# A change to a kernel

A Trainium2 kernel in raw Bass. Each change is traced through the code before it is run; then its result is given, and at the end why.

## The inputs

From the reference program:

~~~python
kernel_name = 'mk_xattn_ffn_d1_seqx_r8_7d802f'
~~~

The reference program's inputs, by name, type and shape:

~~~text
x: float32 [8, 56, 128]
ctx_768: float32 [8, 1500, 96]
L0_xattn_Wq: float32 [128, 512]
L0_xattn_Wk: float32 [96, 512]
L0_xattn_Wv: float32 [96, 512]
L0_xattn_Wout: float32 [512, 128]
L0_xattn_bout: float32 [128]
L0_ffn_clip_x: float32 [1]
L0_ffn_clip_down: float32 [1]
L0_ffn_w_gate: float32 [352, 128]
L0_ffn_w_up: float32 [352, 128]
L0_ffn_w_down: float32 [128, 352]
~~~

## The kernel

This version passes the check below. Parts that the changes do not touch are left out, as marked.

~~~python
import concourse.bass as bass
from concourse import mybir
from contextlib import ExitStack
F32 = mybir.dt.float32
F32R = mybir.dt.float32r
BF16 = mybir.dt.bfloat16
ACT = mybir.ActivationFunctionType
ALU = mybir.AluOpType
AX = mybir.AxisListType
B, S, D = 8, 56, 128
M, C = 1500, 96
H, DH = 8, 64
F = 352
KT = 125
T = M // KT
HQ = H * S
G = 4
GQ = HQ // G
MC = 500
NM = M // MC
CHUNKS = G * NM
PAIRS = B // 2
# ... lines 23 to 31 stand in the diff
SCALE = DH ** -0.5
EPS = 1e-5
QMAX = 127.0
# ... lines 35 to 40 stand in the diff
    with stack:
        def sb(name, shape, dt=F32):
            return stack.enter_context(nc.sbuf_tensor(name, shape, dt))
        def ps(name, cols=512, dt=F32):
            return stack.enter_context(nc.psum_tensor(name, [128, cols], dt))
        def sem(name):
            return stack.enter_context(nc.semaphore(name))
# ... lines 48 to 52 left out
        wvo = sb("wvo", [C, H, D])
        bout = sb("bout", [TOK, D])
        clips = sb("clips", [128, 2])
        sig127 = sb("sig127", [128, 2])
        x_in = sb("x_in", [TOK, PAIRS, D])
        xb = sb("xb", [TOK, PAIRS, D])
# ... lines 59 to 63 left out
        minus_half = sb("minus_half", [TOK, PAIRS])
        xn = sb("xn", [TOK, PAIRS, D])
        xnT = sb("xnT", [D, ALLTOK])
        x1_now = sb("x1_now", [TOK, D])
        x1 = sb("x1", [TOK, PAIRS, D])
# ... lines 69 to 83 stand in the diff
        e_hi = sb("e_hi", [KT, RING, HQ], F32R)
        e_lo = sb("e_lo", [KT, RING, HQ], F32R)
        den_t = sb("den_t", [32, HQ])
        inv_t = sb("inv_t", [C, HQ // 32])
# ... lines 88 to 118 left out
        p_s = [ps(f"p_s{i}") for i in range(2)]
        p_m = ps("p_m", NM * 512)
        p_o = [ps(f"p_o{i}") for i in range(2)]
        p_x = ps("p_x")
        p_mb = [p_m[:, 512 * i:512 * i + 512] for i in range(NM)]
        q_banks = [p_s[0], p_s[1], p_o[0], p_o[1]]
        g_banks = [p_s[0], p_s[1], p_x]
        u_banks = p_mb
        xh_banks = [p_o[0], p_s[1]]
        y_banks = [p_o[0], p_o[1]]
# ... lines 129 to 135 stand in the diff
            w_step w_step2 w_quantised wT_made wT_copied
            xhT_made x1T_made x1T_copied xmax3_step xmax_step xmax_spread xscale_made x_raised x_quantised
            gate_made up_made up2_made silu_made h_made last_h_made h_step hmax_ready hmax_spread hs_made
            h_step2 h_raised h_quantised y_made y_step out_stored""".split()
        sems = {n: sem(n) for n in names}
# ... lines 141 to 192 stand in the diff
        @block.gpsimd
        def _(pool):
            pool.memset(ident[:, :], 0.0).then_inc(s.ident_made, 1)
            pool.wait_ge(s.ident_made, 1)
            pool.memset(minus_half[:, :], -0.5).then_inc(s.consts_made, 1)
            pool.wait_ge(s.consts_made, 1)
            pool.affine_select(out=ident[:, :], in_=ident[:, :], compare_op=ALU.not_equal, fill=1.0,
                               base=0, pattern=[[-1, 128]], channel_multiplier=1).then_inc(s.ident_made, 1)
# ... lines 201 to 239 stand in the diff
            pool.wait_ge(s.up2_made, 1)
            for cols in HALVES:
                pool.tensor_tensor(hh[0:96, 2, cols], silu[0:96, 2, cols], up2[:, cols], ALU.mult)\
                    .then_inc(s.last_h_made, 1)
        @block.scalar
        def _(act):
# ... lines 246 to 253 left out
            for k in range(2):
                act.wait_ge(s.wqk_made, k + 1)
                act.activation(wqk[:, 4 * k:4 * k + 4, :],
                               p_mb[k][:, 0:4 * C].rearrange("p (h c) -> p h c", c=C), ACT.Copy)\
                    .then_inc(s.wqk_copied, 1)
                if k == 0:
                    act.wait_ge(s.xnT_made, 1)
# ... lines 261 to 268 stand in the diff
                act.activation(e_full[0:C, 0, g * GQ:(g + 1) * GQ], q_banks[g][0:C, 0:GQ], ACT.Copy)\
                    .then_inc(s.first_q_full_made, 1)
            act.wait_ge(s.bias_loaded, 48)
# ... lines 272 to 278 stand in the diff
                if h == H - DVE_HEADS - 1:
                    row_copy(0, slice(0, 3 * GQ))
# ... lines 281 to 324 stand in the diff
                if k < 2:
                    act.activation(dst, src[:, 0:F], ACT.Copy).then_inc(s.wT_copied, 1)
                else:
                    act.activation(dst[:, 0:2, :], src[:, 0:2 * D].rearrange("p (f n) -> p f n", n=D), ACT.Copy)
                    act.activation(dst[0:96, 2, :], src[0:96, 2 * D:3 * D], ACT.Copy).then_inc(s.wT_copied, 1)
            act.activation(warm[:, :], sig127[0:1, :], ACT.Silu)
            act.wait_ge(s.x1T_made, 1)
            act.activation(x1T[:, :], p_s[0][:, 0:ALLTOK], ACT.Copy).then_inc(s.x1T_copied, 1)
# ... lines 333 to 341 left out
            for f, (f0, fn) in enumerate(FT):
                act.wait_ge(s.gate_made, f + 1)
                act.activation(silu[0:fn, f, :], g_banks[f][0:fn, 0:ALLTOK], ACT.Silu,
                               scale=xscale[0:fn, f:f + 1]).then_inc(s.silu_made, 1)
# ... lines 346 to 354 left out
        def _(dve):
# ... lines 356 to 362 left out
            for p in range(PAIRS):
                last = dve.bn_stats(stats[:, p, :], x_in[:, p, :])
            last.then_inc(s.ln_step, 1)
            dve.wait_ge(s.ln_step, 1)
            for p in range(PAIRS):
                last = dve.bn_aggr(mv[:, p, :], stats[:, p, :])
            last.then_inc(s.ln_step, 1)
            dve.wait_ge(s.ln_step, 2)
            dve.tensor_scalar(veps[:, :], mv[:, :, 1], EPS, None, ALU.add).then_inc(s.ln_step, 1)
# ... lines 372 to 416 stand in the diff
                    dve.wait_ge(s.pv_done, T * b + T)
                    dve.transpose(den_t[:, :], p_o[par][C:128, 0:HQ]).then_inc(s.norm_step, 1)
                elif step == 1:
                    dve.wait_ge(s.norm_step, done + 1)
                    dve.reciprocal(inv_t[0:32, :], den_t[:, :].rearrange("p (k j) -> p k j", j=32)[:, :, 0])\
                        .then_inc(s.norm_step, 1)
                elif step == 2:
                    dve.wait_ge(s.norm_step, done + 2)
                    dve.tensor_copy(inv_t[32:64, :], inv_t[0:32, :]).then_inc(s.norm_step, 1)
                    dve.tensor_copy(inv_t[64:96, :], inv_t[0:32, :]).then_inc(s.norm_step, 1)
                elif step == 3:
                    dve.wait_ge(s.norm_step, done + 4)
                    dve.transpose(inv[:, :], inv_t[:, :].unsqueeze(2).to_broadcast([C, HQ // 32, 32]))\
                        .then_inc(s.norm_step, 1)
                else:
                    dve.wait_ge(s.norm_step, done + 5)
                    dve.tensor_tensor(attn[:, :, par, :], p_o[par][0:C, 0:HQ].rearrange("p (h i) -> p h i", i=S),
                                      inv[:, :].rearrange("p (h i) -> p h i", i=S), ALU.mult)\
                        .then_inc(s.attn_made, 1)
            def normalise_last():
                step = norm_half
# ... lines 438 to 454 left out
                def scale(k, cols, blocks, heads):
# ... lines 456 to 459 left out
                dve.wait_ge(s.pv_done, T * B)
# ... lines 461 to 469 left out
                scale(*halves[1])
            def residual(p, step, last=False):
# ... lines 472 to 478 stand in the diff
                    dve.bn_stats(stats2[:, :], x1_now[:, :]).then_inc(s.ln2_step, 1)
# ... lines 480 to 487 stand in the diff
                else:
                    dve.wait_ge(s.ln2_step, 5 * p + 2)
                    dve.tensor_scalar(veps2[:, :], mv2[:, 1:2], EPS, None, ALU.add).then_inc(s.veps2_made, 1)
            def layernorm2(p):
                dve.tensor_scalar(x1_now[:, :], x1_now[:, :], mv2[:, 0:1], None, ALU.subtract)\
                    .then_inc(s.x_centred, 1)
# ... lines 494 to 501 stand in the diff
                    dve.reduce_max(wmax[:, k:k + 2], w[:, 0:2, :], AX.X, apply_absolute_value=True)
                    dve.reduce_max(wmax[0:96, k + 2:k + 3], w[0:96, 2, :], AX.X, apply_absolute_value=True)
                dve.reduce_max(wmax[:, 6:7], wd[:, :], AX.X, apply_absolute_value=True).then_inc(s.w_step, 1)
                dve.wait_ge(s.w_step, 2)
                dve.tensor_scalar(wscale[:, :], wmax[:, :], 1.0 / QMAX, None, ALU.mult).then_inc(s.w_step, 1)
                dve.wait_ge(s.w_step, 3)
                dve.reciprocal(winv[:, :], wscale[:, :]).then_inc(s.w_step, 1)
# ... lines 509 to 512 left out
                for w, q, r, cols in jobs:
                    dve.tensor_scalar(wt1[0:w.shape[0], cols], w, r, ROUND, ALU.mult, ALU.add).then_inc(s.w_step, 1)
                for n, (w, q, r, cols) in enumerate(jobs):
                    fn = w.shape[0]
                    dve.wait_ge(s.w_step, 5 + n)
                    dve.tensor_scalar(wt2[0:fn, cols], wt1[0:fn, cols], ROUND, QMAX, ALU.subtract, ALU.min)\
                        .then_inc(s.w_step2, 1)
                for n, (w, q, r, cols) in enumerate(jobs):
# ... lines 521 to 532 stand in the diff
                    dve.wait_ge(s.clip_exp, 1)
# ... lines 534 to 558 stand in the diff
            normalise_last()
            for step in range(4):
                residual(PAIRS - 1, step, last=True)
            dve.wait_ge(s.ln2_step, 5 * PAIRS - 3)
            dve.tensor_scalar(x1_now[:, :], x1_now[:, :], mv2[:, 0:1], None, ALU.subtract).then_inc(s.xmax_step, 1)
            dve.wait_ge(s.xmax_step, 2)
            dve.reduce_max(xmax1[:, :], x1_now[:, :], AX.X, apply_absolute_value=True).then_inc(s.xmax_step, 1)
            dve.wait_ge(s.pow2_made, PAIRS)
            newton(dve, rstd2[:, :], nt2[:, :], veps2[:, :], s.ln2_step, 5 * (PAIRS - 1) + 2)
            dve.tensor_scalar(xmax[:, 3:4], xmax1[:, :], rstd2[:, :], -0.5, ALU.mult, ALU.mult).then_inc(s.xmax_step, 1)
            dve.tensor_scalar(xh[:, PAIRS - 1, :], x1_now[:, :], rstd2[:, :], -0.5, ALU.mult, ALU.mult)\
                .then_inc(s.xh_made, 1)
            dve.wait_ge(s.xmax_spread, 1)
            dve.reduce_max(xs[:, 0:1], p_mb[0][:, 0:2 * TOK], AX.X).then_inc(s.xmax_step, 1)
# ... lines 573 to 604 left out
            for k, cols in enumerate(HALVES):
                dve.wait_ge(s.last_h_made, k + 1)
                last = largest(2 + k, 2, cols)
# ... lines 608 to 639 left out
        def _(pe):
# ... lines 641 to 647 left out
            for h in range(H):
                last = pe.matmul(p_mb[h // 4][:, (h % 4) * C:(h % 4 + 1) * C], wqT[:, h, :], wkT[:, h, :],
                                 start=True, stop=True)
                if h % 4 == 3:
                    last.then_inc(s.wqk_made, 1)
                if h == 3:
# ... lines 654 to 706 stand in the diff
                last.then_inc(s.projected, 1)
            def project_last(p):
                for h in range(H):
                    pe.wait_ge(s.last_attn_made, 1 + h // 4)
                    last = pe.matmul(p_x[0:TOK, 0:D], attn[:, h, :, :].rearrange("c b i -> c (b i)"), wvo[:, h, :],
                                     start=(h == 0), stop=(h == H - 1))
                last.then_inc(s.projected, 1)
            def weights_vo(k):
                if k == 0:
                    pe.wait_ge(s.vo_loaded, 32)
                else:
                    pe.wait_ge(s.wvo_copied, k)
                for j in range(4):
                    last = pe.matmul(p_x[0:C, j * D:(j + 1) * D], wvT[:, 4 * k + j, :], wout[:, 4 * k + j, :],
                                     start=True, stop=True)
                last.then_inc(s.wvo_made, 1)
            def transpose_weights(k):
                o = p_mb[k].bitcast(BF16)
                for f, (f0, fn) in enumerate(FT):
                    if k < 2:
                        last = pe.transpose(o[:, f0:f0 + fn], (wg_q, wu_q)[k][0:fn, f, :], ident16[0:fn, 0:fn])
                    else:
                        last = pe.transpose(o[0:fn, f * D:(f + 1) * D], wd_q[:, f0:f0 + fn], ident16[:, :])
                last.then_inc(s.wT_made, 1)
# ... lines 731 to 742 left out
            for h in range(H):
                if h % 4 == 0:
                    pe.wait_ge(s.wqk_copied, h // 4 + 1)
                last = pe.matmul(q_banks[h // 2][0:C, (h % 2) * S:(h % 2 + 1) * S], wqk[:, h, :],
                                 xnT[:, 0:S], start=True, stop=True)
                if h % 2:
                    last.then_inc(s.first_q_made, 1)
            for p in range(1, PAIRS):
                pe.wait_ge(s.xn_made, p + 1)
                last = pe.transpose(p_x[:, p * TOK:(p + 1) * TOK], xn[:, p, :], ident[0:TOK, 0:TOK])
            last.then_inc(s.xnT_made, 1)
# ... lines 754 to 760 stand in the diff
                    if g == G - 1 and k == 1:
                        pe.wait_ge(s.max_made, G - 1)
                        for i in range(G - 1):
# ... lines 764 to 799 stand in the diff
                pe.transpose(xh_banks[p // 2][:, p * TOK:(p + 1) * TOK], xh[:, p, :], ident[0:TOK, 0:TOK])
                pe.transpose(p_s[0][:, p * TOK:(p + 1) * TOK], x1[:, p, :], ident[0:TOK, 0:TOK])
# ... lines 802 to 811 left out
            pe.wait_ge(s.xh_made, PAIRS)
# ... lines 813 to 830 left out
            for f, (f0, fn) in enumerate(FT):
                pe.wait_ge(s.h_quantised, f + 1)
                for k, cols in enumerate(HALVES):
                    last = pe.matmul(y_banks[k][:, 0:ALLTOK // 2], wdT[0:fn, f, :], hq[0:fn, f, cols],
                                     start=(f == 0), stop=(f == 2))
                    if f == 2:
                        last.then_inc(s.y_made, 1)
def newton(dve, r, t, v, step, n):
    dve.tensor_tensor(t, r, r, ALU.mult).then_inc(step, 1)
    dve.wait_ge(step, n + 1)
    dve.tensor_tensor(t, t, v, ALU.mult).then_inc(step, 1)
    dve.wait_ge(step, n + 2)
    dve.scalar_tensor_tensor(r, t, 3.0, r, ALU.subtract, ALU.mult).then_inc(step, 1)
    dve.wait_ge(step, n + 3)
def kernel(x, ctx_768, L0_xattn_Wq, L0_xattn_Wk, L0_xattn_Wv, L0_xattn_Wout, L0_xattn_bout,
# ... lines 846 to 849 left out
    a = {k: np.asarray(v) for k, v in locals().items() if k not in ("np", "bacc", "run_bass_kernel_spmd")}
    ctx = a["ctx_768"]
# ... lines 852 to 858 stand in the diff
        "wout_d": a["L0_xattn_Wout"].reshape(H, DH, D).transpose(1, 0, 2),
        "bout_d": np.broadcast_to(a["L0_xattn_bout"][None], (TOK, D)),
# ... lines 861 to 872 left out
~~~

## The check

Each version is built for the chip and then run in the instruction-level simulator with its race detector on. The run must end, and the outputs must be finite and agree with the reference within bounds. A version can fail by a data race, a semaphore race, a deadlock, NaN or inf, wrong values, a read of memory that it has not written, or a refusal by the build. The simulator fills memory that was never written with NaN and refuses most reads of bytes that still belong to an earlier tile.

## Change 1, to the kernel above

~~~diff
--- before.py
+++ after.py
@@ -23,9 +23,11 @@
 TOK = 2 * S
 ALLTOK = B * S
 LAG = 3
-CTX_STEPS = (4, 6, 7, 9)
-CHUNK_PLAN = (0, 2, 1, 2, 1, 2, 1, 2, 1)
-FIRST_CHUNK_PLAN = (0, 0, 2, 2, 1, 2, 2, 1, 2)
+NATIVE = (2, 5, 8, 11)
+SPLIT = tuple(t for t in range(T) if t not in NATIVE)
+NS, NN = len(SPLIT), len(NATIVE)
+HALF_S = NS // 2
+FIRST_CHUNK_PLAN = (0, 1, 1, 1, 1, 1, 1, 2, 2, 2)
 FIRST_QUERY_PLAN = (1, 2, 2, 3)
 DVE_HEADS = 2
 RING = 4
@@ -35,6 +37,16 @@
 ROUND = 1.5 * 2.0 ** 23
 HALVES = [slice(0, ALLTOK // 2), slice(ALLTOK // 2, ALLTOK)]
 FT = [(0, 128), (128, 128), (256, 96)]
+def chunks_at(b, t):
+    if t >= T - 2:
+        return [(b + 2, t - (T - 2))] if b + 2 < B else []
+    if b + 1 >= B:
+        return []
+    if b == 0:
+        return [(1, c) for c in range(sum(FIRST_CHUNK_PLAN[:t]), sum(FIRST_CHUNK_PLAN[:t + 1]))]
+    return [(b + 1, t + 2)]
+def splits_before(n):
+    return NS * (n // T) + sum(t < n % T for t in SPLIT)
 def program(nc, x_d, ctxT_d, ctx_d, wqT_d, wkT_d, wvT_d, wout_d, bout_d, clipx_d, clipd_d,
             wg_d, wu_d, wd_d, out_d):
     stack = ExitStack()
@@ -69,15 +81,15 @@
         xh = sb("xh", [TOK, PAIRS, D])
         stats2, mv2 = sb("stats2", [TOK, 6]), sb("mv2", [TOK, 2])
         veps2, rstd2, nt2 = sb("veps2", [TOK, 1]), sb("rstd2", [TOK, 1]), sb("nt2", [TOK, 1])
-        q_hi = sb("q_hi", [C, B, HQ], F32R)
+        q_hi = sb("q_hi", [C + 1, B, HQ], F32R)
         q_lo = sb("q_lo", [C, B, HQ], F32R)
-        q_now = [sb(f"q_now{p}", [C + 1, HQ], F32R) for p in range(2)]
         ctxT_in = [sb(f"ctxT_in{p}", [C, M]) for p in range(2)]
-        ctxT_hi = [sb(f"ctxT_hi{p}", [C + 1, M], F32R) for p in range(2)]
+        ctxT_hi = [sb(f"ctxT_hi{p}", [C + 1, M], F32R) for p in range(3)]
         ctxT_lo = [sb(f"ctxT_lo{p}", [C, M], F32R) for p in range(2)]
-        ctx_in = [sb(f"ctx_in{p}", [KT, T, C]) for p in range(2)]
-        ctx_hi = [sb(f"ctx_hi{p}", [KT, T, D], F32R) for p in range(2)]
-        ctx_lo = [sb(f"ctx_lo{p}", [KT, T, C], F32R) for p in range(2)]
+        ctx_in = [sb(f"ctx_in{p}", [KT, NS, C]) for p in range(2)]
+        ctx_hi = [sb(f"ctx_hi{p}", [KT, NS, D], F32R) for p in range(2)]
+        ctx_lo = [sb(f"ctx_lo{p}", [KT, NS, C], F32R) for p in range(2)]
+        ctx_nat = [sb(f"ctx_nat{p}", [KT, NN, D]) for p in range(2)]
         chunk_max = sb("chunk_max", [GQ, G, NM])
         maxima = [sb(f"maxima{p}", [GQ, G]) for p in range(2)]
         e_full = sb("e_full", [KT, RING, HQ])
@@ -129,7 +141,7 @@
         names = """
             x_loaded qk_loaded vo_loaded bias_loaded ffn_loaded filler_made warm_made ident_made consts_made ones_made
             ln_step pow_made xn_made xnT_made xnT_copied wqk_made wqk_copied wvo_made wvo_copied clip_exp clip_step
-            first_q_made q_copied first_q_full_made first_q_lo_made q_made q_hi_made q_full_made q_lo_made
+            first_q_made first_q_hi_made first_q_full_made first_q_lo_made q_made q_hi_made q_full_made q_lo_made
             last_q_lo_made row_made ctxT_hi_made ctxT_lo_made ctx_hi_made ctx_lo_made
             max_scored chunk_max_made max_made scored exp_made lo_made pv_done norm_step attn_made last_attn_made
             projected x1_made x1_kept ln2_step veps2_made pow2_made x_centred xh_made
@@ -141,52 +153,56 @@
         s = type("Sems", (), sems)
         ctxT_loaded = [sem(f"ctxT_loaded{p}") for p in range(2)]
         ctx_loaded = [sem(f"ctx_loaded{p}") for p in range(2)]
+        nat_loaded = [sem(f"nat_loaded{p}") for p in range(2)]
         norm_half = [sem(f"norm_half{k}") for k in range(2)]
         max_moved = [sem(f"max_moved{p}") for p in range(2)]
         block = stack.enter_context(nc.Block())
-        def batches(eng, batch):
-            batch(0, 0, 0, True, False)
-            with eng.Fori(1, PAIRS) as i:
-                batch(2 * i - 1, 1, i - 1, False, False)
-                batch(2 * i, 0, i, False, False)
-            batch(B - 1, 1, PAIRS - 1, False, True)
+        def key_piece(k):
+            return slice(k * MC, (k + 1) * MC)
         @block.sync
         def _(sp):
-            def load_ctx(b, par, half):
-                sp.dma_start(ctxT_in[par][:, :], ctxT_d[bass.ds(b, 1), :, :].rearrange("o c m -> (o c) m"))\
-                    .then_inc(ctxT_loaded[par], 16)
-                sp.dma_start(ctx_in[par][:, :, :].rearrange("k t c -> k (t c)"),
-                             ctx_d[bass.ds(b, 1), :, :].rearrange("o k n -> (o k) n"))\
-                    .then_inc(ctx_loaded[par], 16)
-            def move_max(b, par):
-                for g in range(G):
-                    sp.wait_ge(s.max_made, G * b + g + 1)
-                    sp.dma_start(q_now[par][C:C + 1, g * GQ:(g + 1) * GQ].bitcast(F32),
-                                 maxima[par][:, g:g + 1]).then_inc(max_moved[par], 16)
+            def load_ctxT(b):
+                sp.dma_start(ctxT_in[b % 2][:, :], ctxT_d[b, :, :]).then_inc(ctxT_loaded[b % 2], 16)
+            def load_ctx(b):
+                sp.dma_start(ctx_in[b % 2][:, :, :].rearrange("k t c -> k (t c)"), ctx_d[b, :, 0:NS * C])\
+                    .then_inc(ctx_loaded[b % 2], 16)
+            def load_nat(b):
+                sp.dma_start(ctx_nat[b % 2][:, :, 0:C],
+                             ctx_d[b, :, NS * C:T * C].rearrange("k (t c) -> k t c", c=C)).then_inc(nat_loaded[b % 2], 16)
+            def move_max(b, g):
+                sp.wait_ge(s.max_made, G * b + g + 1)
+                sp.dma_start(q_hi[C:C + 1, b, g * GQ:(g + 1) * GQ].bitcast(F32),
+                             maxima[b % 2][:, g:g + 1]).then_inc(max_moved[b % 2], 16)
             sp.dma_start(x_in[:, :, :], x_d).then_inc(s.x_loaded, 16)
             sp.dma_start(wqT[:, :, :], wqT_d).then_inc(s.qk_loaded, 16)
-            load_ctx(0, 0, 0)
+            load_ctxT(0)
             sp.wait_ge(s.qk_loaded, 32)
-            load_ctx(1, 1, 0)
+            load_ctxT(1)
+            load_ctx(0)
+            load_nat(0)
+            load_ctx(1)
+            load_nat(1)
             sp.dma_start(wg[:, 0:2, :], wg_d[0:256, :].rearrange("(t p) h -> p t h", p=128)).then_inc(s.ffn_loaded, 16)
             sp.dma_start(wg[0:96, 2, :], wg_d[256:F, :]).then_inc(s.ffn_loaded, 16)
             sp.dma_start(wu[:, 0:2, :], wu_d[0:256, :].rearrange("(t p) h -> p t h", p=128)).then_inc(s.ffn_loaded, 16)
             sp.dma_start(wu[0:96, 2, :], wu_d[256:F, :]).then_inc(s.ffn_loaded, 16)
             sp.dma_start(wd[:, :], wd_d).then_inc(s.ffn_loaded, 16)
-            def load_second_next(b, par, half):
-                sp.wait_ge(s.ctxT_lo_made, b + 1)
-                sp.wait_ge(s.ctx_lo_made, b + 1)
-                load_ctx(b + 2, par, half)
-            load_second_next(0, 0, 0)
-            move_max(1, 1)
-            with sp.Fori(1, PAIRS - 1) as i:
-                load_second_next(2 * i - 1, 1, i)
-                move_max(2 * i, 0)
-                load_second_next(2 * i, 0, i)
-                move_max(2 * i + 1, 1)
-            load_second_next(B - 3, 1, 0)
-            move_max(B - 2, 0)
-            move_max(B - 1, 1)
+            sp.wait_ge(s.ctxT_lo_made, NM)
+            load_ctxT(2)
+            sp.wait_ge(s.ctx_lo_made, 2)
+            load_ctx(2)
+            for b in range(B - 1):
+                move_max(b + 1, 0)
+                if b:
+                    sp.wait_ge(s.pv_done, T * b)
+                    load_nat(b + 1)
+                for g in range(1, G):
+                    move_max(b + 1, g)
+                if b + 3 < B:
+                    sp.wait_ge(s.ctxT_lo_made, NM * (b + 2))
+                    load_ctxT(b + 3)
+                    sp.wait_ge(s.ctx_lo_made, 2 * (b + 2))
+                    load_ctx(b + 3)
             sp.wait_ge(s.y_step, 2)
             sp.dma_start(out_d[:, HALVES[0]], y[:, HALVES[0]]).then_inc(s.out_stored, 16)
             sp.wait_ge(s.out_stored, 32)
@@ -201,39 +217,45 @@
             pool.wait_ge(s.ident_made, 2)
             pool.tensor_copy(ident16[:, :], ident[:, :]).then_inc(s.ident_made, 1)
             pool.wait_ge(s.ident_made, 3)
-            def ones(p):
-                pool.memset(ctxT_hi[p][C:C + 1, :].bitcast(F32), -1.0).then_inc(s.ones_made, 1)
-                pool.wait_ge(s.ones_made, 2 * p + 1)
-                pool.memset(ctx_hi[p][:, :, C:D].bitcast(F32), 1.0).then_inc(s.ones_made, 1)
-                pool.wait_ge(s.ones_made, 2 * p + 2)
-            ones(0)
+            pool.memset(ctxT_hi[0][C:C + 1, :].bitcast(F32), -1.0).then_inc(s.ones_made, 1)
+            pool.wait_ge(s.ones_made, 1)
+            pool.memset(ctx_hi[0][:, :, C:D].bitcast(F32), 1.0).then_inc(s.ones_made, 1)
+            pool.wait_ge(s.ones_made, 2)
+            pool.memset(ctx_nat[0][:, :, C:D], 1.0).then_inc(s.ones_made, 1)
+            pool.wait_ge(s.ones_made, 3)
             pool.wait_ge(s.ln_step, 3)
             pool.tensor_tensor(rstd[:, :], veps[:, :], minus_half[:, :], ALU.pow).then_inc(s.pow_made, 1)
             pool.wait_ge(s.pow_made, 1)
-            ones(1)
-            pool.wait_ge(s.ctxT_hi_made, 1)
+            pool.memset(ctxT_hi[1][C:C + 1, :].bitcast(F32), -1.0).then_inc(s.ones_made, 1)
+            pool.wait_ge(s.ones_made, 4)
+            pool.memset(ctx_hi[1][:, :, C:D].bitcast(F32), 1.0).then_inc(s.ones_made, 1)
+            pool.wait_ge(s.ones_made, 5)
+            pool.memset(ctx_nat[1][:, :, C:D], 1.0).then_inc(s.ones_made, 1)
+            pool.wait_ge(s.ones_made, 6)
+            pool.memset(ctxT_hi[2][C:C + 1, :].bitcast(F32), -1.0).then_inc(s.ones_made, 1)
+            pool.wait_ge(s.ones_made, 7)
+            pool.wait_ge(s.ctxT_hi_made, NM)
             pool.tensor_tensor(ctxT_lo[0][:, :], ctxT_in[0][:, :], ctxT_hi[0][0:C, :], ALU.subtract)\
-                .then_inc(s.ctxT_lo_made, 1)
+                .then_inc(s.ctxT_lo_made, NM)
             pool.wait_ge(s.first_q_full_made, G)
-            pool.tensor_tensor(q_lo[:, 0, :], e_full[0:C, 0, :], q_now[0][0:C, :], ALU.subtract)\
+            pool.tensor_tensor(q_lo[:, 0, :], e_full[0:C, 0, :], q_hi[0:C, 0, :], ALU.subtract)\
                 .then_inc(s.first_q_lo_made, 1)
             for h in range(H - DVE_HEADS):
                 pool.wait_ge(s.q_full_made, h + 1)
                 pool.tensor_tensor(q_lo[:, 1:B, h * S:(h + 1) * S],
                                    q_full[h].rearrange("p (b i) -> p b i", i=S),
-                                   q_hi[:, 1:B, h * S:(h + 1) * S], ALU.subtract).then_inc(s.q_lo_made, 1)
-            def batch(b, par, half, first, last):
-                for t in range(T):
-                    n = T * b + t
-                    k = t % RING
+                                   q_hi[0:C, 1:B, h * S:(h + 1) * S], ALU.subtract).then_inc(s.q_lo_made, 1)
+            for n in range(T * B):
+                b, t = divmod(n, T)
+                if t in SPLIT:
+                    k = n % RING
                     pool.wait_ge(s.exp_made, 2 * n + 2)
                     pool.tensor_tensor(e_lo[:, k, :], e_full[:, k, :], e_hi[:, k, :], ALU.subtract)\
                         .then_inc(s.lo_made, 1)
-                    if not first and not last and par == 0 and t == 8:
-                        pool.wait_ge(s.veps2_made, half)
-                        pool.tensor_tensor(rstd2[:, :], veps2[:, :], minus_half[:, 0:1], ALU.pow)\
-                            .then_inc(s.pow2_made, 1)
-            batches(pool, batch)
+                if b % 2 and b >= 3 and t == 1:
+                    pool.wait_ge(s.veps2_made, (b - 1) // 2)
+                    pool.tensor_tensor(rstd2[:, :], veps2[:, :], minus_half[:, 0:1], ALU.pow)\
+                        .then_inc(s.pow2_made, 1)
             pool.wait_ge(s.veps2_made, PAIRS)
             pool.tensor_tensor(rstd2[:, :], veps2[:, :], minus_half[:, 0:1], ALU.pow).then_inc(s.pow2_made, 1)
             pool.wait_ge(s.silu_made, 3)
@@ -261,8 +283,8 @@
                     act.activation(xnT[:, 0:TOK], p_mb[2][:, 0:TOK], ACT.Copy, scale=-0.5).then_inc(s.xnT_copied, 1)
             for g in range(G):
                 act.wait_ge(s.first_q_made, g + 1)
-                act.activation(q_now[0][0:C, g * GQ:(g + 1) * GQ], q_banks[g][0:C, 0:GQ], ACT.Copy)\
-                    .then_inc(s.q_copied, 1)
+                act.activation(q_hi[0:C, 0, g * GQ:(g + 1) * GQ], q_banks[g][0:C, 0:GQ], ACT.Copy)\
+                    .then_inc(s.first_q_hi_made, 1)
             act.wait_ge(s.xnT_made, 2)
             act.activation(xnT[:, TOK:ALLTOK], p_x[:, TOK:ALLTOK], ACT.Copy, scale=-0.5).then_inc(s.xnT_copied, 1)
             for g in range(G):
@@ -272,7 +294,7 @@
             act.activation(sig127[:, :], clips[:, :], ACT.Exp, scale=-1.0).then_inc(s.clip_exp, 1)
             def row_copy(k, cols):
                 act.wait_ge(s.row_made, k + 1)
-                act.activation(q_now[0][C:C + 1, cols], p_x[C:C + 1, cols], ACT.Copy)\
+                act.activation(q_hi[C:C + 1, 0, cols], p_x[C:C + 1, cols], ACT.Copy)\
                     .then_inc(max_moved[0], 8 * G)
             for h in range(H):
                 q_psum = q_banks[h % 4][0:C, S:ALLTOK]
@@ -281,44 +303,49 @@
                 if h == H - DVE_HEADS:
                     row_copy(1, slice(3 * GQ, HQ))
                 act.wait_ge(s.q_made, h + 1)
-                act.activation(q_hi[:, 1:B, h * S:(h + 1) * S], q_psum.rearrange("p (b i) -> p b i", i=S), ACT.Copy)\
+                act.activation(q_hi[0:C, 1:B, h * S:(h + 1) * S], q_psum.rearrange("p (b i) -> p b i", i=S), ACT.Copy)\
                     .then_inc(s.q_hi_made, 1)
                 if h < H - DVE_HEADS:
                     act.activation(q_full[h], q_psum, ACT.Copy).then_inc(s.q_full_made, 1)
-            act.wait_ge(s.q_hi_made, H)
-            def copy_q(b, par):
-                act.activation(q_now[par][0:C, :], q_hi[:, bass.ds(b, 1), :].rearrange("c o n -> c (o n)"),
-                               ACT.Copy).then_inc(s.q_copied, 1)
-            def split_ctx_hi(b, par, half, part):
-                if part == 0:
-                    act.wait_ge(ctx_loaded[par], 16 * half + 16)
-                tiles = slice(part * 3, part * 3 + 3)
-                act.activation(ctx_hi[par][:, tiles, 0:C], ctx_in[par][:, tiles, :], ACT.Copy)\
+            def split_ctxT_hi(b, k):
+                if k == 0:
+                    act.wait_ge(ctxT_loaded[b % 2], 16 * (b // 2 + 1))
+                    if b >= 3:
+                        act.wait_ge(s.scored, T * (b - 2))
+                act.activation(ctxT_hi[b % 3][0:C, key_piece(k)], ctxT_in[b % 2][:, key_piece(k)], ACT.Copy)\
+                    .then_inc(s.ctxT_hi_made, 1)
+            def split_ctx_hi(b, k):
+                if k == 0:
+                    act.wait_ge(ctx_loaded[b % 2], 16 * (b // 2 + 1))
+                    if b >= 2:
+                        act.wait_ge(s.pv_done, T * (b - 1))
+                tiles = slice(k * HALF_S, (k + 1) * HALF_S)
+                act.activation(ctx_hi[b % 2][:, tiles, 0:C], ctx_in[b % 2][:, tiles, :], ACT.Copy)\
                     .then_inc(s.ctx_hi_made, 1)
-            def batch(b, par, half, first, last):
-                if not last and not first:
-                    copy_q(b + 1, 1 - par)
-                for t in range(T):
-                    n = T * b + t
-                    k = t % RING
-                    if first and t == 1:
-                        copy_q(b + 1, 1 - par)
-                    if first and t in (2, 6):
-                        part = t // 4
-                        act.wait_ge(s.wvo_made, part + 1)
-                        act.activation(wvo[:, 4 * part:4 * part + 4, :],
-                                       p_x[0:C, 0:4 * D].rearrange("p (h c) -> p h c", c=D), ACT.Copy)\
-                            .then_inc(s.wvo_copied, 1)
-                    if not last and t in CTX_STEPS:
-                        split_ctx_hi(b + 1, 1 - par, half + par, CTX_STEPS.index(t))
-                    act.wait_ge(s.scored, n + 1)
-                    if not (first and t < RING):
-                        act.wait_ge(s.pv_done, n - RING + 1)
-                    act.activation(e_hi[:, k, :], p_s[t % 2][0:KT, 0:HQ], ACT.Exp, scale=SCALE)\
+            for n in range(T * B):
+                b, t = divmod(n, T)
+                k = n % RING
+                if b == 0 and t in (2, 6):
+                    part = t // 4
+                    act.wait_ge(s.wvo_made, part + 1)
+                    act.activation(wvo[:, 4 * part:4 * part + 4, :],
+                                   p_x[0:C, 0:4 * D].rearrange("p (h c) -> p h c", c=D), ACT.Copy)\
+                        .then_inc(s.wvo_copied, 1)
+                act.wait_ge(s.scored, n + 1)
+                if n >= RING:
+                    act.wait_ge(s.pv_done, n - RING + 1)
+                if t in SPLIT:
+                    act.activation(e_hi[:, k, :], p_s[n % 2][0:KT, 0:HQ], ACT.Exp, scale=SCALE)\
                         .then_inc(s.exp_made, 1)
-                    act.activation(e_full[:, k, :], p_s[t % 2][0:KT, 0:HQ], ACT.Exp, scale=SCALE)\
+                    act.activation(e_full[:, k, :], p_s[n % 2][0:KT, 0:HQ], ACT.Exp, scale=SCALE)\
                         .then_inc(s.exp_made, 1)
-            batches(act, batch)
+                else:
+                    act.activation(e_full[:, k, :], p_s[n % 2][0:KT, 0:HQ], ACT.Exp, scale=SCALE)\
+                        .then_inc(s.exp_made, 2)
+                if t in (3, 6) and b + 1 < B:
+                    split_ctx_hi(b + 1, t // 3 - 1)
+                if t in (5, 8, 11) and b + 2 < B:
+                    split_ctxT_hi(b + 2, t // 3 - 1)
             for k, dst in enumerate((wgT[:, :], wuT[:, :], wdT[:, :, :])):
                 src = p_mb[k].bitcast(BF16)
                 act.wait_ge(s.wT_made, k + 1)
@@ -372,45 +399,47 @@
             dve.wait_ge(s.ln_step, 3)
             dve.wait_ge(s.pow_made, 1)
             newton(dve, rstd[:, :], nt[:, :], veps[:, :], s.ln_step, 3)
-            def split_ctxT_hi(b, par, half, first=False):
-                dve.wait_ge(ctxT_loaded[par], 16 * half + 16)
-                if not first:
-                    dve.wait_ge(s.scored, T * (b - 1))
-                dve.tensor_copy(ctxT_hi[par][0:C, :], ctxT_in[par][:, :]).then_inc(s.ctxT_hi_made, 1)
             for p in range(PAIRS):
-                if p == 1:
-                    split_ctxT_hi(0, 0, 0, True)
                 dve.tensor_scalar(xn[:, p, :], x_in[:, p, :], mv[:, p, 0:1], rstd[:, p:p + 1],
                                   ALU.subtract, ALU.mult).then_inc(s.xn_made, 1)
-            def split_ctxT_lo(b, par):
-                dve.wait_ge(s.ctxT_hi_made, b + 1)
-                dve.tensor_tensor(ctxT_lo[par][:, :], ctxT_in[par][:, :], ctxT_hi[par][0:C, :], ALU.subtract)\
-                    .then_inc(s.ctxT_lo_made, 1)
-            def split_ctx_lo(b, par):
-                dve.wait_ge(s.ctx_hi_made, 4 * (b + 1))
-                dve.tensor_tensor(ctx_lo[par][:, :, :], ctx_in[par][:, :, :], ctx_hi[par][:, :, 0:C],
+            def first_ctxT_hi(b):
+                dve.wait_ge(ctxT_loaded[b], 16)
+                dve.tensor_copy(ctxT_hi[b][0:C, :], ctxT_in[b][:, :]).then_inc(s.ctxT_hi_made, NM)
+            first_ctxT_hi(0)
+            def split_ctxT_lo(b, k):
+                dve.wait_ge(s.ctxT_hi_made, NM * b + k + 1)
+                if k == 0 and b >= 2:
+                    dve.wait_ge(s.scored, T * (b - 1))
+                dve.tensor_tensor(ctxT_lo[b % 2][:, key_piece(k)], ctxT_in[b % 2][:, key_piece(k)],
+                                  ctxT_hi[b % 3][0:C, key_piece(k)], ALU.subtract).then_inc(s.ctxT_lo_made, 1)
+            def split_ctx_lo(b, k):
+                dve.wait_ge(s.ctx_hi_made, 2 * b + k + 1)
+                if k == 0 and b >= 2:
+                    dve.wait_ge(s.pv_done, T * (b - 1))
+                tiles = slice(k * HALF_S, (k + 1) * HALF_S)
+                dve.tensor_tensor(ctx_lo[b % 2][:, tiles, :], ctx_in[b % 2][:, tiles, :], ctx_hi[b % 2][:, tiles, 0:C],
                                   ALU.subtract).then_inc(s.ctx_lo_made, 1)
             def chunk(b, c):
                 dve.wait_ge(s.max_scored, CHUNKS * b + c + 1)
                 dve.reduce_max(chunk_max[:, c // NM, c % NM:c % NM + 1], p_mb[c % NM][0:GQ, 0:MC], AX.X)\
                     .then_inc(s.chunk_max_made, 1)
-            def group(b, par, g):
+            def group(b, g):
                 dve.wait_ge(s.chunk_max_made, CHUNKS * b + NM * g + NM)
-                dve.reduce_max(maxima[par][:, g:g + 1], chunk_max[:, g, :], AX.X).then_inc(s.max_made, 1)
+                dve.reduce_max(maxima[b % 2][:, g:g + 1], chunk_max[:, g, :], AX.X).then_inc(s.max_made, 1)
             for c in range(CHUNKS):
                 chunk(0, c)
                 if c >= NM and c % NM == 0:
-                    group(0, 0, c // NM - 1)
-            group(0, 0, G - 1)
-            split_ctxT_hi(1, 1, 0, True)
+                    group(0, c // NM - 1)
+            group(0, G - 1)
+            first_ctxT_hi(1)
             dve.wait_ge(ctx_loaded[0], 16)
-            dve.tensor_copy(ctx_hi[0][:, :, 0:C], ctx_in[0][:, :, :]).then_inc(s.ctx_hi_made, 4)
+            dve.tensor_copy(ctx_hi[0][:, :, 0:C], ctx_in[0][:, :, :]).then_inc(s.ctx_hi_made, 2)
             for h in range(H - DVE_HEADS, H):
                 dve.wait_ge(s.q_hi_made, h + 1)
                 heads_q = slice(h * S, (h + 1) * S)
                 dve.tensor_tensor(q_lo[:, 1:B, heads_q],
                                   q_banks[h % 4][0:C, S:ALLTOK].rearrange("p (b i) -> p b i", i=S),
-                                  q_hi[:, 1:B, heads_q], ALU.subtract).then_inc(s.last_q_lo_made, 1)
+                                  q_hi[0:C, 1:B, heads_q], ALU.subtract).then_inc(s.last_q_lo_made, 1)
             def normalise(b, par, step):
                 done = 5 * b
                 if step == 0:
@@ -472,7 +501,7 @@
                 if step == 0:
                     dve.wait_ge(s.projected, p + 1)
                     dve.tensor_tensor(x1_now[:, :], p_x[0:TOK, 0:D],
-                                      xb[:, bass.ds(p, 1), :].rearrange("t o n -> t (o n)"), ALU.add)\
+                                      xb[:, p, :], ALU.add)\
                         .then_inc(s.x1_made, 1)
                 elif step == 1:
                     dve.wait_ge(s.x1_made, p + 1)
@@ -480,8 +509,7 @@
                 elif step == 2:
                     dve.wait_ge(s.ln2_step, 5 * p + 1)
                     if not last:
-                        dve.tensor_scalar(x1[:, bass.ds(p, 1), :].rearrange("t o n -> t (o n)"), x1_now[:, :],
-                                          1.0, None, ALU.mult).then_inc(s.x1_kept, 1)
+                        dve.tensor_scalar(x1[:, p, :], x1_now[:, :], 1.0, None, ALU.mult).then_inc(s.x1_kept, 1)
                     dve.bn_aggr(mv2[:, :], stats2[:, :]).then_inc(s.ln2_step, 1)
                     if last:
                         dve.tensor_copy(x1[:, PAIRS - 1, :], x1_now[:, :]).then_inc(s.x1_kept, 1)
@@ -494,8 +522,7 @@
                 dve.wait_ge(s.pow2_made, p + 1)
                 newton(dve, rstd2[:, :], nt2[:, :], veps2[:, :], s.ln2_step, 5 * p + 2)
                 dve.wait_ge(s.x_centred, p + 1)
-                dve.tensor_scalar(xh[:, bass.ds(p, 1), :].rearrange("t o n -> t (o n)"), x1_now[:, :],
-                                  rstd2[:, :], -0.5, ALU.mult, ALU.mult).then_inc(s.xh_made, 1)
+                dve.tensor_scalar(xh[:, p, :], x1_now[:, :], rstd2[:, :], -0.5, ALU.mult, ALU.mult).then_inc(s.xh_made, 1)
             def quantise_weights():
                 dve.wait_ge(s.ffn_loaded, 80)
                 for k, w in ((0, wg), (3, wu)):
@@ -521,12 +548,10 @@
                     dve.wait_ge(s.w_step2, 1 + n)
                     dve.tensor_scalar(q, wt2[0:w.shape[0], cols], -QMAX - 1, None, ALU.max)\
                         .then_inc(s.w_quantised, 1)
-            def batch(b, par, half, first, last):
-                nxt, nhalf = b + 1, half + par
-                if not last and not first:
-                    split_ctxT_hi(nxt, 1 - par, nhalf)
-                split_ctx_lo(b, par)
-                if first:
+            for b in range(B):
+                if b == 0:
+                    split_ctx_lo(0, 0)
+                    split_ctx_lo(0, 1)
                     dve.wait_ge(s.bias_loaded, 48)
                     dve.tensor_tensor(xb[:, :, :], x_in[:, :, :],
                                       bout[:, :].unsqueeze(1).to_broadcast([TOK, PAIRS, D]), ALU.add)
@@ -534,25 +559,27 @@
                     dve.tensor_scalar(sig127[:, :], sig127[:, :], 1.0, QMAX, ALU.add, ALU.mult)\
                         .then_inc(s.clip_step, 1)
                     dve.wait_ge(s.clip_step, 1)
-                    dve.reciprocal(sig127[:, :], sig127[:, :]).then_inc(s.attn_made, 1)
-                if last:
-                    for step in range(5):
-                        normalise(b - 1, 1 - par, step)
+                    dve.reciprocal(sig127[:, :], sig127[:, :])
+                for t in range(T):
+                    at = chunks_at(b, t)
+                    for nb, c in at:
+                        chunk(nb, c)
+                    if t <= 2 and b + 1 < B:
+                        split_ctxT_lo(b + 1, t)
+                    if 3 <= t <= 7 and b:
+                        normalise(b - 1, (b - 1) % 2, t - 3)
+                    if t in (5, 7) and b + 1 < B:
+                        split_ctx_lo(b + 1, (t - 5) // 2)
+                    if b % 2 == 0 and b and t >= T - 3:
+                        for step in ((0,), (1,), (2, 3))[t - (T - 3)]:
+                            residual((b - 2) // 2, step)
+                    if b % 2 and b >= 3 and t == 8:
+                        layernorm2((b - 3) // 2)
+                    for nb, c in at:
+                        if c % NM == NM - 1:
+                            group(nb, c // NM)
+                if b == B - 1:
                     quantise_weights()
-                    return
-                for c in range(CHUNKS):
-                    chunk(nxt, c)
-                    if not first and 2 <= c <= 6:
-                        normalise(b - 1, 1 - par, c - 2)
-                    if not first and par == 0 and 8 <= c:
-                        residual(half - 1, c - 8)
-                    if c >= NM and c % NM == 0:
-                        group(nxt, 1 - par, c // NM - 1)
-                group(nxt, 1 - par, G - 1)
-                split_ctxT_lo(nxt, 1 - par)
-                if not first and par == 0:
-                    layernorm2(half - 1)
-            batches(dve, batch)
             dve.reduce_max(xmax[:, 0:3], xh[:, 0:3, :], AX.X, apply_absolute_value=True).then_inc(s.xmax3_step, 1)
             dve.wait_ge(s.xmax3_step, 1)
             dve.reduce_max(xmax[:, 2:3], xmax[:, 0:3], AX.X).then_inc(s.xmax_step, 1)
@@ -654,53 +681,62 @@
                     pe.wait_ge(s.ident_made, 2)
                     pe.wait_ge(s.xn_made, 1)
                     pe.transpose(p_mb[2][:, 0:TOK], xn[:, 0, :], ident[0:TOK, 0:TOK]).then_inc(s.xnT_made, 1)
-            def max_chunk(b, par, c, first=False):
+            def max_chunk(b, c, first=False):
                 g, k = c // NM, c % NM
-                if c == 0:
-                    pe.wait_ge(s.ctxT_hi_made, b + 1)
-                if first or c == 0:
-                    pe.wait_ge(s.q_copied, g + 1 if first else b + G)
-                if not (first and c < NM):
+                if g == 0:
+                    pe.wait_ge(s.ctxT_hi_made, NM * b + k + 1)
+                if first:
+                    pe.wait_ge(s.first_q_hi_made, g + 1)
+                elif b == 1:
+                    pe.wait_ge(s.q_hi_made, H)
+                if CHUNKS * b + c >= NM:
                     pe.wait_ge(s.chunk_max_made, CHUNKS * b + c - NM + 1)
-                pe.matmul(p_mb[k][0:GQ, 0:MC], q_now[par][0:C, g * GQ:(g + 1) * GQ],
-                          ctxT_hi[par][0:C, k * MC:(k + 1) * MC], start=True, stop=True).then_inc(s.max_scored, 1)
-            def scores(b, par, half, t, first):
-                n = T * b + t
+                pe.matmul(p_mb[k][0:GQ, 0:MC], q_hi[0:C, b, g * GQ:(g + 1) * GQ],
+                          ctxT_hi[b % 3][0:C, key_piece(k)], start=True, stop=True).then_inc(s.max_scored, 1)
+            def scores(n):
+                b, t = divmod(n, T)
                 if t == 0:
-                    pe.wait_ge(s.ctxT_lo_made, b + 1)
-                    if first:
+                    pe.wait_ge(s.ctxT_lo_made, NM * (b + 1))
+                    if b == 0:
                         pe.wait_ge(s.first_q_lo_made, 1)
-                    else:
-                        pe.wait_ge(max_moved[par], 16 * G * (half + 1))
-                if not (first and t < 2):
+                if n >= 2:
                     pe.wait_ge(s.exp_made, 2 * (n - 1))
                 keys = slice(t * KT, (t + 1) * KT)
-                o = p_s[t % 2][0:KT, 0:HQ]
-                pe.matmul(o, ctxT_lo[par][:, keys], q_now[par][0:C, :], start=True, stop=False)
-                pe.matmul(o, ctxT_hi[par][0:C, keys], q_lo[:, bass.ds(b, 1), :].rearrange("c o n -> c (o n)"),
-                          start=False, stop=False)
-                if first and t == 0:
-                    pe.wait_ge(max_moved[0], 16 * G)
-                pe.matmul(o, ctxT_hi[par][:, keys], q_now[par][:, :], start=False, stop=True).then_inc(s.scored, 1)
-            def weighted(b, par, t, early=False):
-                n = T * b + t
-                k = t % RING
+                o = p_s[n % 2][0:KT, 0:HQ]
+                pe.matmul(o, ctxT_lo[b % 2][:, keys], q_hi[0:C, b, :], start=True, stop=False)
+                pe.matmul(o, ctxT_hi[b % 3][0:C, keys], q_lo[:, b, :], start=False, stop=False)
                 if t == 0:
-                    pe.wait_ge(s.ctx_lo_made, b + 1)
-                    if early:
+                    pe.wait_ge(max_moved[b % 2], 16 * G * (b // 2 + 1))
+                pe.matmul(o, ctxT_hi[b % 3][:, keys], q_hi[:, b, :], start=False, stop=True).then_inc(s.scored, 1)
+            def weighted(n):
+                b, t = divmod(n, T)
+                k, o = n % RING, p_o[b % 2]
+                if t == 0:
+                    if b < 2:
                         pe.wait_ge(s.last_q_lo_made, DVE_HEADS)
                     else:
-                        pe.wait_ge(s.attn_made, b)
+                        pe.wait_ge(s.attn_made, b - 1)
+                if t in NATIVE:
+                    j = NATIVE.index(t)
+                    if j == 0:
+                        pe.wait_ge(nat_loaded[b % 2], 16 * (b // 2 + 1))
+                    pe.wait_ge(s.exp_made, 2 * n + 2)
+                    pe.matmul(o[:, 0:HQ], ctx_nat[b % 2][:, j, :], e_full[:, k, :], start=(t == 0), stop=(t == T - 1),
+                              skip_group_check=True).then_inc(s.pv_done, 1)
+                    return
+                j = SPLIT.index(t)
+                if j % HALF_S == 0:
+                    pe.wait_ge(s.ctx_lo_made, 2 * b + j // HALF_S + 1)
                 pe.wait_ge(s.exp_made, 2 * n + 1)
-                pe.matmul(p_o[par][:, 0:HQ], ctx_hi[par][:, t, :], e_hi[:, k, :], start=(t == 0), stop=False,
+                pe.matmul(o[:, 0:HQ], ctx_hi[b % 2][:, j, :], e_hi[:, k, :], start=(t == 0), stop=False,
                           skip_group_check=True)
-                pe.matmul(p_o[par][0:C, 0:HQ], ctx_lo[par][:, t, :], e_hi[:, k, :], start=False, stop=False,
+                pe.matmul(o[0:C, 0:HQ], ctx_lo[b % 2][:, j, :], e_hi[:, k, :], start=False, stop=False,
                           skip_group_check=True)
-                pe.wait_ge(s.lo_made, n + 1)
-                pe.matmul(p_o[par][:, 0:HQ], ctx_hi[par][:, t, :], e_lo[:, k, :], start=False, stop=(t == T - 1),
+                pe.wait_ge(s.lo_made, splits_before(n) + 1)
+                pe.matmul(o[:, 0:HQ], ctx_hi[b % 2][:, j, :], e_lo[:, k, :], start=False, stop=(t == T - 1),
                           skip_group_check=True).then_inc(s.pv_done, 1)
             def project(p):
-                pe.wait_ge(s.attn_made, 2 * p + 3)
+                pe.wait_ge(s.attn_made, 2 * p + 2)
                 for h in range(H):
                     last = pe.matmul(p_x[0:TOK, 0:D], attn[:, h, :, :].rearrange("c b i -> c (b i)"), wvo[:, h, :],
                                      start=(h == 0), stop=(h == H - 1))
@@ -754,7 +790,7 @@
             heads = iter(range(H))
             for g, n_heads in enumerate(FIRST_QUERY_PLAN):
                 for k in range(NM):
-                    max_chunk(0, 0, NM * g + k, first=True)
+                    max_chunk(0, NM * g + k, first=True)
                 if g == 0:
                     pe.wait_ge(s.xnT_copied, 2)
                 for k in range(n_heads):
@@ -764,36 +800,28 @@
                             last = row(i)
                         last.then_inc(s.row_made, 1)
                     query(next(heads))
-            pe.wait_ge(s.ones_made, 2)
+            pe.wait_ge(s.ones_made, 7)
             pe.wait_ge(max_moved[0], 8 * G)
             pe.wait_ge(s.max_made, G)
             row(G - 1).then_inc(s.row_made, 1)
-            def batch(b, par, half, first, last):
-                for t in range(T):
-                    scores(b, par, half, t, first)
-                    plan = FIRST_CHUNK_PLAN if first else CHUNK_PLAN
-                    if not last:
-                        for c in range(sum(plan[:t]), sum(plan[:t + 1])):
-                            max_chunk(b + 1, 1 - par, c)
-                    if not first and par == 0 and t == 6:
-                        project(half - 1)
-                    if first and t in (1, 5):
-                        weights_vo(t // 4)
-                    if t >= LAG:
-                        weighted(b, par, t - LAG, early=first)
-                    elif not first:
-                        weighted(b - 1, 1 - par, T - LAG + t)
-            batch(0, 0, 0, True, False)
-            pe.wait_ge(s.q_lo_made, H - DVE_HEADS)
-            pe.wait_ge(s.ones_made, 4)
-            with pe.Fori(1, PAIRS) as i:
-                batch(2 * i - 1, 1, i - 1, False, False)
-                batch(2 * i, 0, i, False, False)
-            batch(B - 1, 1, PAIRS - 1, False, True)
+            for n in range(T * B):
+                b, t = divmod(n, T)
+                if n == T:
+                    pe.wait_ge(s.q_lo_made, H - DVE_HEADS)
+                scores(n)
+                for nb, c in chunks_at(b, t):
+                    max_chunk(nb, c)
+                if b % 2 == 0 and b and t == 8:
+                    project((b - 2) // 2)
+                if b == 0 and t in (1, 5):
+                    weights_vo(t // 4)
+                if n >= LAG:
+                    weighted(n - LAG)
+            for n in range(T * B - LAG, T * B):
+                weighted(n)
             pe.wait_ge(s.w_quantised, 7)
-            for t in range(T - LAG, T):
-                transpose_weights(t - (T - LAG))
-                weighted(B - 1, 1, t)
+            for k in range(3):
+                transpose_weights(k)
             pe.wait_ge(s.xh_made, PAIRS - 1)
             pe.wait_ge(s.x1_kept, PAIRS - 1)
             for p in range(PAIRS - 1):
@@ -852,7 +880,7 @@
     arrays = {
         "x_in_d": a["x"].reshape(PAIRS, TOK, D).transpose(1, 0, 2),
         "ctxT_d": ctx.transpose(0, 2, 1),
-        "ctx_d": ctx.reshape(B, T, KT, C).transpose(0, 2, 1, 3).reshape(B, KT, T * C),
+        "ctx_d": ctx.reshape(B, T, KT, C)[:, SPLIT + NATIVE].transpose(0, 2, 1, 3).reshape(B, KT, T * C),
         "wqT_d": a["L0_xattn_Wq"].reshape(D, H, DH).transpose(2, 1, 0),
         "wkT_d": a["L0_xattn_Wk"].reshape(C, H, DH).transpose(2, 1, 0),
         "wvT_d": a["L0_xattn_Wv"].reshape(C, H, DH).transpose(2, 1, 0),
~~~

### Trace

1. Diff, in order.
- Constants: NATIVE (2,5,8,11), SPLIT the other 8 key tiles, HALF_S=4, `chunks_at`, `splits_before`.
- SBUF: `q_now` goes, `q_hi` gains row 96; `ctxT_hi` has three buffers; ctx tiles shrink to 8; `ctx_nat` is new.
- SP: unrolled loads, `nat_loaded`, `move_max` into `q_hi`.
- Pool: seven ones memsets, `e_lo` for SPLIT only.
- ACT: splits of `ctxT_hi` in thirds and `ctx_hi` in halves; native tiles add 2 to `exp_made`.
- DVE: per-t schedule, `attn_made` loses the clip increment.
- PE: native fp32 matmuls in `p_o`, weight transposes after the last `weighted`.
- Host: `ctx_d` reordered.

2. Space per partition: -3584 (`q_now`) +6000 (`ctxT_hi`) -3072 -4096 -3072 (`ctx_in`, `ctx_hi`, `ctx_lo`) +4096 (`ctx_nat`) = -3728 bytes. It shrinks.

3. Chunk plan: FIRST_CHUNK_PLAN sums to 12 over t=0..9, and t=10,11 give (2,0),(2,1). For b=1, t=0..9 gives (2,2)..(2,11). For b=6, t=10 gives none, since b+2=8. PE and DVE call the same function in the same order, so `max_scored` and `chunk_max_made` match. `CHUNKS*b+c-NM+1` protects each of the three `p_mb` banks. Closed.

4. Exponent ring: can `e_full` be overwritten under a reader? ACT at n waits `pv_done` n-3, so `weighted(n-4)` has ended. A split one waited for `splits_before+1` on `lo_made`; a native one reads `e_full` itself. `exp_made` is 2n+2 after each tile in both branches, so `2*(n-1)` for the `p_s` bank still holds. Closed. Native matmuls have fp32 on both operands; t=0 is split (start) and t=11 native (stop).

5. `ctxT_hi[b%3]`: at b=3 ACT waits `scored` 12, all of batch 0, including the max chunks issued earlier on PE and the lo split that `scores` waited for. `ctxT_in`: `load_ctxT(3)` waits `ctxT_lo_made` 6, the end of batch 1's split. `load_nat(b+1)` waits `pv_done` 12b, which ends batch b-1, the same parity. `ctx_hi` and `ctx_lo` for b+1 wait `pv_done` 12b. Closed.

6. Maxima: `max_moved[b%2]` must reach 64*(b//2+1). Batch 0 receives 32+32 from ACT, later batches four DMAs of 16. `group(2,0)` rewrites `maxima[0]` only after `max_chunk(2,2)`, behind `scores(12)`, and row 0 moved before `scores(0)` ended. Row 96 of `q_hi` is written before the 97-row matmul reads it. `ones_made` 7 covers every ones column. Closed.

7. `attn_made` without the clip increment: `weighted` for b=2 waits 1 (`normalise(0)`, `p_o[0]` read out); `project(0)` waits 2. `normalise(2)` rewrites `attn` in batch 3, after DVE waited `projected` 1. `ln2_step` still gains 5 per pair; Pool's power at b=3, t=1 waits `veps2_made` 1 from b=2, t=11. No cycle: `normalise(b-1)` at t=3 needs `weighted(12b-1)`, issued by PE at t=2. Each ctxT load for b+2 is released by DVE's t=2 in batch b, before ACT's t=5.

8. `ctxT_lo_made` has two writers: Pool's `.then_inc(s.ctxT_lo_made, NM)` for batch 0, and DVE's +1 per piece. Batch 0, t=0 has no chunk, so `split_ctxT_lo(1, 0)` waits only for DVE's own `ctxT_hi_made` and is unordered with Pool. Can PE's wait for 3 pass without Pool? At t=1 DVE waits `chunk(1,0)`, which PE issues after `scores(0)`. Hence DVE can contribute only 1 beforehand, and 3 needs Pool's increment. The value is unambiguous, though the increments are unordered.

9. `ctx_hi_made` also has two writers. DVE adds 2 for batch 0 (`dve.tensor_copy(ctx_hi[0][:, :, 0:C], ctx_in[0][:, :, :])`), and ACT adds 1 at b=0, t=3 through `split_ctx_hi(1, 0)`. DVE's `split_ctx_lo(0, 0)` waits `2 * b + k + 1` = 1. Can ACT's 1 meet that wait?

10. What ACT needs for n=3: `scored` 4, `ctx_loaded[1]` 16, `wvo_made` 1. No `pv_done` wait applies, since n < RING. PE for scores 0..3 needs, among others, `ctxT_lo_made`, `first_q_lo_made`, `max_moved`, `q_hi_made` 8, `ctxT_hi_made` 4 (DVE's `first_ctxT_hi(1)`, just before the copy), and `chunk_max_made` 11. `weighted(0)`, the first PE operation to wait for `ctx_lo_made` or `last_q_lo_made`, is issued after `scores(3)`. DVE's copy itself waits on `ctx_loaded[0]`, and ACT's split on `ctx_loaded[1]`; neither DMA's completion says anything about DVE's +2. So no printed line orders DVE's +2 before ACT's +1.

11. Does the old code have this? There DVE waited for `4 * (b + 1)` = 4 after its own +4, and ACT could add only 1 before `pv_done` held it. That wait could only be met with DVE's increment. The new threshold of 1 can be met by ACT alone, and the first thing after it reads `ctx_hi[0]`.

12. Does DVE program order close it? The copy precedes the wait on the same engine, with two `q_lo` subtractions between. The vector engine page of the Trainium skill says the drain alone does not make a same-engine read after write safe, though one intervening operation removed the stale read when measured. The data is therefore likely right in a run, and in likely timing DVE's +2 comes far before ACT's tile 3. The semaphore, however, no longer identifies its producer. The second wait, for 2, needs DVE's increment, because ACT's next half at t=6 lies behind `pv_done`.

13. Remaining places: `ctx.reshape(...)[:, SPLIT + NATIVE]` matches `0:NS*C` and `NS*C:T*C`. The weight transposes use `p_mb` after batch 7's chunks are reduced and `w_quantised` is 7. `sig127` is read by ACT after `wT_made`, behind later DVE increments. Where `q_full` lies is left out, so an alias with an early-written tile cannot be tested.

14. Values, bounds, space and slot reuse close. Two points remain: unordered increments of `ctxT_lo_made` (harmless by value), and `ctx_hi_made` at threshold 1, where either DVE's or ACT's increment can satisfy the wait. The second is what a semaphore race check looks for; whether it counts DVE's earlier increment as settled is open. The forecast leans narrowly to a semaphore race, met in batch 0.

Verdict before the run: it fails with a semaphore race (chance of passing: 48 in 100).

### Result

The version failed with a semaphore race.

~~~text
SemaphoreRace: Activation (I-418) increments semaphore 133:ctx_hi_made from 2 to 3 and is not ordered after DVE (I-917)'s wait for it >= 1, which can be met by DVE (I-911) (incremented it to 2) and also by this update: on hardware the wait may pass after either.
~~~

## Trying a fix

Steps 9 to 12 found it: I-911 is DVE's `+2`, I-917 its wait for 1, I-418 ACT's unordered increment from 2 to 3. ACT must first wait for 2. Step 8's pair on `ctxT_lo_made` is unordered too, though its value is unambiguous; there DVE is also made to wait first for Pool's `NM`.

~~~diff
--- before.py
+++ after.py
@@ -318,4 +318,5 @@
                 if k == 0:
                     act.wait_ge(ctx_loaded[b % 2], 16 * (b // 2 + 1))
+                    act.wait_ge(s.ctx_hi_made, 2 * b)
                     if b >= 2:
                         act.wait_ge(s.pv_done, T * (b - 1))
@@ -408,4 +409,5 @@
             first_ctxT_hi(0)
             def split_ctxT_lo(b, k):
+                dve.wait_ge(s.ctxT_lo_made, NM * b)
                 dve.wait_ge(s.ctxT_hi_made, NM * b + k + 1)
                 if k == 0 and b >= 2:
~~~

Each second producer now starts after the first one's increment, which alone reaches the new threshold; for later batches the counts are the engine's own earlier increments. No cycle appears: DVE's batch 0 copy needs nothing from ACT's tile 3, and Pool's subtraction needs only early DVE work. No count or space total changes. The remaining risk is another fault that the first one hid, perhaps resting on a line left out, so passing is likely but not certain. Chance of passing: 80 in 100.

The patched version passed the check.

The run confirms the patch, though not on a chip. It cures the fault by ordering ACT's increment, giving up any overlap of that split with DVE's first copy. The `ctxT_lo_made` hunk was not tested alone. The pair on `ctxT_lo_made` differs in one respect from the pair that the message names: DVE can add only 1 before PE's wait for 3 passes, so it cannot meet that wait alone. "the engine's own earlier increments" omits batch 0's share from the other engine.

## Why change 1 failed

One rule decides: an increment that a wait did not count is safe when it is ordered after the wait, or after the increments that the wait counted. Before the change the threshold was 4, of which ACT could add only 1 before `pv_done` held it.

On a chip the data is probably right anyway, as step 12 says.

The trace in hindsight. The forecast before the run was right, with the right semaphore and wait. Steps 9 to 12 decided it.

Step 7 is false in one clause: "Each ctxT load for b+2 is released by DVE's t=2 in batch b". The SP loop at b issues `load_ctxT(b + 3)` after `NM * (b + 2)`, so the load for b+2 follows DVE's t=2 in batch b-1 (Pool's first split for b=0). Its conclusion survives.

Step 10 understates one wait. `max_chunk(1, 1)`, issued before `scores(3)`, waits for `ctxT_hi_made` 5, not 4; the 3 that `first_ctxT_hi(1)` adds meets both, so the argument stands.

Step 14 left open whether DVE's earlier increment settles the wait. It does not while ACT's increment is ordered after neither that increment nor the wait.

Step 14 calls the unordered increments of `ctxT_lo_made` harmless by value. Step 8's count holds, since 3 needs Pool's increment, but the rule does not clear them by order: DVE's 1 was ordered, on the printed lines, after neither PE's wait nor Pool's increment. No message reported it, and the patched version orders it as well, so no run shows whether that wait was needed to pass.

To carry over. When two engines increment one semaphore, check at each wait on it, and again when a change lowers its threshold, whether increments that the wait is not meant to count can help to reach the threshold before those that it is meant to count. If so, order them after the wait or after the increments that the wait is meant to count; program order between the wait and its intended producer is not enough.
